# A change to a kernel

A Trainium2 kernel in raw Bass. Each change is traced through the code before it is run; then its result is given, and at the end why.

## The inputs

The reference program's inputs, by name, type and shape:

~~~text
L0_attn_x: float32 [1, 2048, 128]
L0_attn_in_proj_w: float32 [772, 128]
L0_attn_conv_w: float32 [512, 4]
L0_attn_conv_b: float32 [512]
L0_attn_dt_bias: float32 [4]
L0_attn_A_log: float32 [4]
L0_attn_D: float32 [4]
L0_attn_norm_w: float32 [256]
L0_attn_out_proj_w: float32 [128, 256]
L0_attn_ln_w: float32 [128]
L0_attn_ln_b: float32 [128]
L0_ffn_wqkv: float32 [2, 128, 1536]
L0_ffn_q_scale: float32 [2, 64]
L0_ffn_k_scale: float32 [2, 64]
L0_ffn_wo: float32 [2, 512, 128]
L0_ffn_ln_g: float32 [2, 128]
L0_ffn_ln_b: float32 [2, 128]
L0_ffn_w1: float32 [2, 128, 682]
L0_ffn_b1: float32 [2, 682]
L0_ffn_w2: float32 [2, 341, 128]
L0_ffn_b2: float32 [2, 128]
L1_attn_w_down_q: float32 [64, 128]
L1_attn_w_down_kv: float32 [64, 128]
L1_attn_w_up_q: float32 [1024, 64]
L1_attn_w_up_k: float32 [1024, 64]
L1_attn_w_up_v: float32 [1024, 64]
L1_attn_w_out: float32 [128, 1024]
L1_attn_ln_scale: float32 [128]
L1_attn_ln_bias: float32 [128]
L1_ffn_input_ids: int32 [2, 64]
L1_ffn_gate_w: float32 [16, 128]
L1_ffn_gate_b: float32 [16]
L1_ffn_w13: float32 [16, 128, 128]
L1_ffn_w2: float32 [16, 128, 64]
L1_ffn_w13_s: float32 [128, 128]
L1_ffn_w2_s: float32 [128, 64]
~~~

## The kernel

This version passes the check below. Parts that the changes do not touch are left out, as marked.

~~~python
import concourse.bass as bass
from concourse import mybir
from concourse.alu_op_type import AluOpType as ALU
from contextlib import ExitStack
import numpy as np
F32 = mybir.dt.float32
F32R = mybir.dt.float32r
BF16 = mybir.dt.bfloat16
ACT = mybir.ActivationFunctionType
AX = mybir.AxisListType
P = 128
D = 128
S = 2048
T = S // P
CH = 512
NC = S // CH
# ... lines 17 to 19 left out
        self.eng, self.sem, self.n = eng, sem, 0
# ... lines 21 to 24 left out
class Space:
    used = []
    def __init__(self, nc, name):
        self.nc, self.name, self.stack = nc, name, ExitStack()
# ... lines 29 to 33 left out
    def sb(self, name, shape, dt=F32):
        return self.stack.enter_context(self.nc.sbuf_tensor(f"{self.name}.{name}", shape, dt))
    def ps(self, name, shape, dt=F32):
        return self.stack.enter_context(self.nc.psum_tensor(f"{self.name}_{name}", shape, dt))
    def sem(self, name):
        holder = self.nc.semaphore(f"{self.name}_{name}")
        sem = holder.__enter__()
        Space.used.append((holder, sem))
        return sem
# ... lines 43 to 45 left out
        def _(pool):
            for _, sem in Space.used:
                pool.sem_clear(sem)
    while Space.used:
        Space.used.pop()[0].__exit__(None, None, None)
def normalise(nc, name, src, dst, scale=None, shift=None, residual=None):
# ... lines 52 to 88 left out
                def _(pool):
                    nc.gpsimd.tensor_tensor(residual[:], residual[:], shift.unsqueeze(1).broadcast_to([P, T, D]),
                                            ALU.add).then_inc(shifted, 1)
            @block.scalar
            def _(act):
                act.wait_ge(eps_ready, 1)
                act.wait_ge(var_ready, 1)
                nc.scalar.activation(spread[:], moments[:, :, 1], ACT.Sqrt,
                                     bias=eps[:, 0:1]).then_inc(std_ready, 1)
HEADS_S, HEAD_S, STATE = 4, 64, 128
# ... lines 99 to 101 left out
    ident, upto, after, ones = const["ident"], const["upto"], const["after"], const["ones"]
# ... lines 103 to 108 left out
        rows = sp.sb("rows", [P, 3 * HEADS_S + 2 * D])
# ... lines 110 to 115 left out
        w_loaded = sp.sem("w_loaded")
# ... lines 117 to 124 left out
            turn_done, xT_ready, pads = sa.sem("turn_done"), sa.sem("xT_ready"), sa.sem("pads")
# ... lines 126 to 129 left out
                def _(sync):
                    for dst, src in ((w_xbc, "w_xbc"), (w_zdt, "w_zdt"), (conv_w, "conv_w"), (conv_b, "conv_b"),
                                     (rows, "ss_rows"), (norm_w, "norm_w"), (w_out, "w_out_s")):
                        sync.dma_start(dst[:], dram[src]).then_inc(w_loaded, 16)
                @block.gpsimd
                def _(pool):
                    nc.gpsimd.memset(raw[:, :, 0:TAPS - 1], 0.0).then_inc(pads, 1)
# ... lines 137 to 214 left out
            sums = sb_.ps("sums", [P, CH])
# ... lines 216 to 243 left out
                def _(act):
                    nc.scalar.activation(a_exp[:], a_log, ACT.Exp).then_inc(d_a, 1)
                    act.wait_ge(d_v, 1)
                    nc.scalar.activation(e[:], size[:], ACT.Exp, scale=-1.0).then_inc(d_a, 1)
                    act.wait_ge(d_v, 2)
                    nc.scalar.activation(lu[:], u[:], ACT.Ln).then_inc(d_a, 1)
                    act.wait_ge(sums_done, 1)
                    nc.scalar.activation(grow[:], sums[:, 0:3 * HT].rearrange("p (k n) -> p k n", k=3), ACT.Exp)\
                        .then_inc(grown, 1)
                @block.tensor
                def _(pe):
                    pe.wait_ge(d_v, 3)
                    flat = decay[:].rearrange("p t h -> p (t h)")
                    for k, mask in enumerate((upto, after, ones)):
                        ins = nc.tensor.matmul(sums[:, k * HT:(k + 1) * HT], mask[:], flat, start=True, stop=True)
                    ins.then_inc(sums_done, 1)
# ... lines 260 to 395 left out
            m = {n: sd.sem(n) for n in ("turn_done", "yT_ready", "prod_done", "out_ready", "total_ready", "rms_ready",
                                        "order", "eps_ready", "sq")}
# ... lines 398 to 450 left out
HEADS_L, HEAD_L, WINDOW = 8, 64, 64
INNER_L = HEADS_L * HEAD_L
PAIRS = HEADS_L // 2
KEYS = WINDOW + P
# ... lines 455 to 465 left out
        loaded = sp.sem("loaded")
# ... lines 467 to 487 left out
        sums = s.ps("sums", [P, 1, CH])
        v_ps = s.ps("v_ps", [P, 1, CH])
        m = {n: s.sem(n) for n in ("turn_done", "low_ready", "high_ready", "zeroed", "proj_done", "square_ready",
                                   "cos_done", "sin_done", "rot_ready", "sums_done", "norms_ready", "v_done",
                                   "v_read", "unit_set", "ln_ready", "inv_ready", "coarse_ready", "parts_ready",
                                   "spread_done", "scaled")}
# ... lines 494 to 497 left out
            def _(sync):
                for d, n in ((wqkv, f"wqkv{layer}"), (wrot, f"wrot{layer}"), (scales, f"scales{layer}"),
                             (wo, f"wo{layer}")):
                    sync.dma_start(d[:], dram[n]).then_inc(loaded, 16)
# ... lines 502 to 621 left out
            def _(pool):
                for n in range(N):
                    c, f = divmod(n, F)
                    pool.wait_ge(m["cos_done"], n + 1)
                    pool.wait_ge(m["sin_done"], n + 1)
                    nc.gpsimd.tensor_tensor(qkT[:, f, cols(c)], rotated[:, n % 2], turned_by[:, n % 2], ALU.add)\
                        .then_inc(m["rot_ready"], 1)
def attend_local(nc, const, layer, band, qkT, v, wo, src, dst):
    ident = const["ident"]
    HH = HEADS_L // 2
    U = 2 * T
    W = 2 * P
    SCALE = 8.0
    with Space(nc, f"lt{layer}") as s:
        probs = s.sb("probs", [P, 2, HH, W])
        before = s.sb("before", [P, 2, HH * P])
# ... lines 638 to 651 left out
        with nc.Block() as block:
# ... lines 653 to 697 left out
                def output(t):
                    pe.wait_ge(m["oT_ready"], 2 * t + 2)
                    if t >= 1:
                        pe.wait_ge(m["added"], t)
                    for k in range(PAIRS):
                        ins = nc.tensor.matmul(prod[:, 0:D], qkT[:, k, t * P:(t + 1) * P], wo[:, k], start=(k == 0),
                                               stop=(k == PAIRS - 1))
                    ins.then_inc(m["prod_done"], 1)
# ... lines 706 to 745 left out
            def _(dve):
                nc.vector.memset(probs[:], 0.0).then_inc(m["zeroed"], 1)
                def biases(u):
                    dve.wait_ge(m["sim_done"], u + 1)
                    lo = first_key(u)
                    scores = sim[:, u % 2, :, 0:2 * KEYS].rearrange("p b (k n) -> p b k n", k=2)[:, :, :, lo:]
# ... lines 752 to 777 left out
                        nc.vector.tensor_tensor(dst[:, t], prod[:, 0:D], src[:, t], ALU.add).then_inc(m["added"], 1)
def feed_forward(nc, dram, const, layer, x):
    ident = const["ident"]
    with Space(nc, f"ff{layer}") as sp:
# ... lines 782 to 794 left out
        loaded = sp.sem("loaded")
        with Space(nc, f"fp{layer}") as s:
# ... lines 797 to 800 left out
            m = {n: s.sem(n) for n in ("turn_done", "hT_ready", "a_done", "g_done", "gelu_ready", "hidden_ready",
                                       "prod_done", "added", "biased", "half_ready", "eps_set", "stats_ready",
                                       "var_ready", "std_ready", "recip_ready", "h_ready")}
            shifted = [s.sem(f"shifted{g}") for g in range(NC)]
            with nc.Block() as block:
                @block.sync
                def _(sync):
                    half = slice(D // 2, D)
# ... lines 809 to 817 left out
                def _(pool):
                    nc.gpsimd.memset(h[0:1, 0, D // 2:D], 0.0)
                    nc.gpsimd.tensor_copy(h[:, :, 0:D // 2], x[:, :, 0:D // 2]).then_inc(m["half_ready"], 1)
                    pool.wait_ge(loaded, 5 * 16)
                    for g in range(NC):
                        pool.wait_ge(shifted[g], 32)
                    pool.wait_ge(m["half_ready"], 1)
                    nc.gpsimd.tensor_tensor(x[:], x[:], b2[:].unsqueeze(1).broadcast_to([P, T, D]), ALU.add)\
                        .then_inc(m["biased"], 1)
                @block.tensor
                def _(pe):
# ... lines 829 to 836 left out
                    def up(n):
# ... lines 838 to 877 left out
                def _(dve):
# ... lines 879 to 907 left out
                    def add(t):
                        dve.wait_ge(m["prod_done"], t + 1)
                        dve.wait_ge(m["biased"], 1)
                        nc.vector.tensor_tensor(x[:, t], x[:, t], prod[:, t % 2, 0:D], ALU.add).then_inc(m["added"], 1)
# ... lines 912 to 924 left out
def local_transformer(nc, dram, const, x, cur):
    with Space(nc, "lt") as sp:
        tables = {"cos": sp.sb("cos", [P, 2, S]), "sin": sp.sb("sin", [P, 2, S]),
# ... lines 928 to 930 left out
                  "loaded": nc.alloc_semaphore("tables_loaded"), "count": 3 * 16}
# ... lines 932 to 937 left out
                def _(sync):
                    for n in ("cos", "sin", "head_sum"):
                        sync.dma_start(tables[n][:], dram[n]).then_inc(tables["loaded"], 16)
                    sync.dma_start(band32[:], dram["band"]).then_inc(got, 16)
                    sync.dma_start(copy32[:], dram["head_copy"]).then_inc(got, 16)
                @block.vector
                def _(dve):
                    dve.wait_ge(got, 32)
                    nc.vector.tensor_copy(tables["band"][:], band32[:])
                    nc.vector.tensor_copy(tables["head_copy"][:], copy32[:])
        for layer in range(DEPTH):
            attention_layer(nc, dram, const, tables, layer, x if layer == 0 else cur, cur)
            clear_semaphores(nc)
        with nc.Block() as block:
            @block.vector
            def _(dve):
                nc.vector.tensor_tensor(x[:], x[:], cur[:], ALU.add)
# ... lines 955 to 976 stand in the diff
            w_down = s.sb("w_down", [P, 2 * LATENT])
# ... lines 978 to 992 stand in the diff
                    for d, n in ((norm, "g_norm"), (w_down, "w_down"), (w_v, "w_v"), (w_o, "w_o")):
# ... lines 994 to 1005 stand in the diff
                        if g >= 2:
                            pe.wait_ge(m["hT_ready"], g - 1)
                        for k in range(4):
                            ins = nc.tensor.transpose(turned[:, g % 2, k * P:(k + 1) * P], acc[:, 4 * g + k], ident[:])
                        ins.then_inc(m["turn_done"], 1)
                    pe.wait_ge(m["loaded"], 4 * 16)
                    for c_ in range(NC):
                        pe.wait_ge(m["hT_ready"], c_ + 1)
                        if c_ >= 2:
                            pe.wait_ge(m["c_ready"], c_ - 1)
                        nc.tensor.matmul(down[:, c_ % 2], w_down[:], hT[:, c_ * CH:(c_ + 1) * CH], start=True,
                                         stop=True).then_inc(m["down_done"], 1)
                    for t in range(T):
# ... lines 1019 to 1033 stand in the diff
                    for g in range(NC):
                        dve.wait_ge(m["turn_done"], g + 1)
# ... lines 1036 to 1107 stand in the diff
                dve.wait_ge(m["low_ready"], n)
            dst, table = ((by_cos, cos), (by_sin, sin))[swap]
            nc.vector.tensor_tensor(dst[:], side[:], table[:, bass.ds(chunk * CH, CH)], ALU.mult)\
                .then_inc(m["side_free"], 1)
        def part_of(kind, chunk, part, rows=slice(0, P)):
            return k_part[rows, part] if kind == 0 else q_pair[rows, part, bass.ds(chunk * CH, CH)]
        def piece_pool_add(pool, use, n):
            pool.wait_ge(m["side_free"], use + 2)
            nc.gpsimd.tensor_tensor(by_cos[:], by_cos[:], by_sin[:], ALU.add).then_inc(m["roped"], 1)
        def piece_act(act, kind, chunk, n, k_sent):
# ... lines 1118 to 1120 left out
            nc.scalar.activation(part_of(kind, chunk, 0), by_cos[:], ACT.Copy).then_inc(m["high_ready"], 1)
        def piece_pool_low(pool, kind, chunk, n):
            pool.wait_ge(m["high_ready"], n + 1)
            nc.gpsimd.tensor_tensor(part_of(kind, chunk, 1), by_cos[:], part_of(kind, chunk, 0).bitcast(F32),
                                    ALU.subtract).then_inc(m["low_ready"], 1)
        def send_k(sync, turn, chunk, n):
            sync.wait_ge(m["low_ready"], n + 1)
            for head in range(2):
# ... lines 1129 to 1193 stand in the diff
                    kind, c_ = n % 2, n // 2
                    dve.wait_ge(m["high_ready"], n + 1)
                    nc.vector.tensor_tensor(part_of(kind, c_, 1), cos_part[:, n % 2],
                                            part_of(kind, c_, 0).bitcast(F32), ALU.subtract)\
                        .then_inc(m["low_ready"], 1)
                dve.wait_ge(cos_loaded, 32)
                for n in range(PIECES):
                    c_ = n // 2
                    if n >= 2:
                        dve.wait_ge(m["low_ready"], n - 1)
                    for swap, (dst, table) in enumerate(((cos_part, cos), (sin_part, sin))):
                        use = 2 * n + swap
# ... lines 1206 to 1210 left out
                rest(PIECES - 1)
            @block.scalar
            def _(act):
                for n in range(PIECES):
                    kind, c_ = n % 2, n // 2
                    act.wait_ge(m["roped"], n + 1)
                    if kind == 0 and c_:
# ... lines 1218 to 1225 stand in the diff
            for b in range(4):
                if b == 2 and rest is not None:
                    pe.wait_ge(m["exp_done"], rest)
                for part in range(2):
                    ins = nc.tensor.matmul(score[:, b], q[:, part], k_of(b), start=(part == 0), stop=(part == 1))
                if b:
                    ins.then_inc(m["score_done"], 1)
        def row_max(dve, slot, before):
# ... lines 1234 to 1238 left out
            nc.vector.scalar_tensor_tensor(out=bias[:, slot:slot + 1], in0=most[:, slot, 0:1],
                                           scalar=most[:, slot, 1:2], in1=most[:, slot, 2:3], op0=ALU.min,
                                           op1=ALU.min).then_inc(m["bias_ready"], 1)
        def exps(act, slot, w, r, count):
            act.wait_ge(m["bias_ready"], count)
            for k in range(2):
                nc.scalar.activation(probs[:, slot, k * 2 * CH:(k + 1) * 2 * CH],
                                     score[:, 2 * k:2 * k + 2].rearrange("p b n -> p (b n)"), ACT.Exp,
# ... lines 1247 to 1273 stand in the diff
                .then_inc(m["sums_added"], 1)
# ... lines 1275 to 1291 stand in the diff
            @block.sync
            def _(sync):
# ... lines 1294 to 1333 stand in the diff
                        with pe.Fori(0, NC) as j:
                            for w in range(2):
                                U = 8 * g + 2 * j + w
# ... lines 1337 to 1353 stand in the diff
                                    scores(pe, q, k_of, 2 * G + 1, 2 * G + 2)
                                    def turn_group(k):
                                        pe.wait_ge(m["odd_copied" if k % 2 else "even_copied"], 2 * G + k // 2 + 1)
                                        for t in range(MERGED):
                                            ins = nc.tensor.transpose(turned[:, k % 2, t * P:(t + 1) * P],
                                                                      probs[:, r % 2, (MERGED * k + t) * P:
                                                                            (MERGED * k + t + 1) * P], ident[:])
                                        ins.then_inc(m["turn_done"], 1)
                                    turn_group(0)
                                    turn_group(1)
# ... lines 1364 to 1389 stand in the diff
                row_max(dve, 0, 0)
                with dve.Fori(0, PAIRS_G // 2) as i:
                    for turn in range(2):
                        g = 2 * i + turn
                        with dve.Fori(0, NC) as j:
                            for w in range(2):
                                U = 8 * g + 2 * j + w
                                for r in range(RT):
                                    G = 4 * U + r
                                    row_max(dve, (r + 1) % 2, 3 * G + 3)
# ... lines 1400 to 1417 stand in the diff
                act.sem_inc(m["mixed_ready"], 1)
                exps(act, 0, 0, 0, 1)
                with act.Fori(0, PAIRS_G // 2) as i:
                    for turn in range(2):
                        g = 2 * i + turn
                        with act.Fori(0, NC) as j:
                            for w in range(2):
                                U = 8 * g + 2 * j + w
                                for r in range(RT):
                                    G = 4 * U + r
                                    act.wait_ge(m["turn_done"], 4 * G + 2)
                                    nc.scalar.activation(*copied(w, r, 1), ACT.Copy).then_inc(m["odd_copied"], 1)
                                    exps(act, (r + 1) % 2, w if r < RT - 1 else 1 - w, (r + 1) % RT, G + 2)
                                    act.wait_ge(m["turn_done"], 4 * G + 4)
                                    nc.scalar.activation(*copied(w, r, 3), ACT.Copy).then_inc(m["odd_copied"], 1)
# ... lines 1433 to 1445 stand in the diff
GROUPS = EXPERTS // 2 + 1
def experts(nc, dram, const, x):
    ident = const["ident"]
    E = EXPERTS
    with Space(nc, "e") as sp:
        xT = sp.sb("xT", [P, S])
        w_gate = sp.sb("w_gate", [P, GROUPS, P])
        w_up = sp.sb("w_up", [P, GROUPS, P])
# ... lines 1454 to 1457 left out
        w_loaded = sp.sem("w_loaded")
        with Space(nc, "ea") as s:
            router = s.sb("router", [P, E])
            rows = s.sb("rows", [P, E])
# ... lines 1462 to 1464 left out
            score = s.sb("score", [P, T, E])
# ... lines 1466 to 1474 left out
            m = {n: s.sem(n) for n in ("loaded", "turn_done", "xT_ready", "score_done", "score_ready", "zeroed",
                                       "comb_ready", "comb_done", "order", "combT_ready", "high_ready")}
            with nc.Block() as block:
                @block.sync
                def _(sync):
                    for d, n in ((router, "router"), (rows, "router_bias"), (lower, "lower"), (copy32, "head_copy")):
                        sync.dma_start(d[:], dram[n]).then_inc(m["loaded"], 16)
                    for d, n in ((w_gate, "w_gate"), (w_up, "w_up_e"), (w_down, "w_down_e")):
                        sync.dma_start(d[:], dram[n]).then_inc(w_loaded, 16)
# ... lines 1484 to 1503 left out
                def _(act):
                    for g in range(NC):
                        act.wait_ge(m["turn_done"], g + 1)
                        nc.scalar.activation(xT[:, g * CH:(g + 1) * CH], turned[:, g % 2], ACT.Copy)\
                            .then_inc(m["xT_ready"], 1)
                    act.wait_ge(m["score_done"], 1)
                    nc.scalar.activation(score[:].rearrange("p t e -> p (t e)"), score_ps[:, 0:T * E], ACT.Sigmoid)\
                        .then_inc(m["score_ready"], 1)
                @block.gpsimd
                def _(pool):
                    nc.gpsimd.memset(comb[:], 0.0).then_inc(m["zeroed"], 1)
# ... lines 1515 to 1545 left out
                    nc.vector.tensor_copy(parts[:], combT[:]).then_inc(m["high_ready"], 1)
                    dve.wait_ge(m["high_ready"], 1)
                    nc.vector.tensor_tensor(parts[32:64], combT[32:64], parts[32:64].bitcast(F32), ALU.subtract)
        with Space(nc, "eb") as s:
# ... lines 1550 to 1557 left out
            with nc.Block() as block:
                @block.tensor
                def _(pe):
                    pe.wait_ge(w_loaded, 3 * 16)
                    def up(n):
                        c, g = divmod(n, GROUPS)
                        cols = slice(c * CH, (c + 1) * CH)
# ... lines 1565 to 1587 left out
                def _(act):
                    for n in range(NC * GROUPS):
                        act.wait_ge(m["g_done"], n + 1)
                        if n >= 2:
                            act.wait_ge(m["mult_done"], n - 1)
                        nc.scalar.activation(gated[:, n % 2], g_ps[:, n % 2], ACT.Silu).then_inc(m["silu_ready"], 1)
                @block.vector
                def _(dve):
# ... lines 1596 to 1611 left out
                    def add(t):
                        dve.wait_ge(m["prod_done"], t + 1)
                        nc.vector.tensor_tensor(x[:, t], x[:, t], prod[:, t % 2, 0:D], ALU.add).then_inc(m["added"], 1)
# ... lines 1615 to 1622 left out
def build(nc, dram, out, stages=4):
    with Space(nc, "top") as top:
# ... lines 1625 to 1627 left out
        const["x_loaded"], const["loaded"] = nc.alloc_semaphore("x_loaded"), nc.alloc_semaphore("consts_loaded")
# ... lines 1629 to 1633 left out
            def _(sync):
                sync.dma_start(x_tok[:], dram["x"].rearrange("(t p) d -> p t d", p=P)).then_inc(const["x_loaded"], 16)
                for n in ("ident", "upto", "after"):
                    sync.dma_start(const[n][:], dram[n]).then_inc(const["loaded"], 16)
            @block.vector
            def _(dve):
                nc.vector.memset(const["ones"][:], 1.0)
                dve.wait_ge(const["loaded"], const["count"])
                nc.vector.tensor_copy(const["ident16"][:], const["ident"][:])
# ... lines 1643 to 1654 left out
                def _(sync):
                    sync.dma_start(out.rearrange("(t p) d -> p t d", p=P), last[:]).then_inc(stored, 16)
                    sync.wait_ge(stored, 16)
def _layout(i):
    f = {k: np.asarray(v) for k, v in i.items()}
    a = {}
    def rows(*vs):
# ... lines 1662 to 1677 left out
    half = np.arange(0, HEAD_L, 2, dtype=np.float32)
# ... lines 1679 to 1696 left out
    swap = np.r_[HEAD_L // 2:HEAD_L, 0:HEAD_L // 2]
# ... lines 1698 to 1713 left out
    a["w_v"] = f["L1_attn_w_up_v"].reshape(PAIRS_G, P, LATENT).transpose(1, 0, 2)
    a["w_o"] = f["L1_attn_w_out"].T.reshape(PAIRS_G, P, D).transpose(1, 0, 2)
    order = np.r_[0:HEAD_G:2, 1:HEAD_G:2]
    turned = np.r_[1:HEAD_G:2, 0:HEAD_G:2]
    ups = []
    for name in ("L1_attn_w_up_q", "L1_attn_w_up_k"):
# ... lines 1720 to 1727 stand in the diff
    cos, sin = (np.concatenate([t(freqs), t(freqs)], 1)[:, ::2] for t in (np.cos, np.sin))
    a["g_cos"] = np.concatenate([cos.T] * 4).astype(np.float32)
    a["g_sin"] = np.concatenate([-sin.T, sin.T] * 2).astype(np.float32)
    a["router"] = f["L1_ffn_gate_w"].T
    a["router_bias"] = rows(f["L1_ffn_gate_b"])
    e = np.arange(EXPERTS)
# ... lines 1734 to 1741 left out
def kernel(**inputs):
# ... lines 1743 to 1748 left out
    dram = {n: nc.dram_tensor(n, a.shape, _mybir.dt.from_np(a.dtype), kind="ExternalInput").ap()
# ... lines 1750 to 1754 left out
~~~

## The check

Each version is built for the chip and then run in the instruction-level simulator with its race detector on. The run must end, and the outputs must be finite and agree with the reference within bounds. A version can fail by a data race, a semaphore race, a deadlock, NaN or inf, wrong values, a read of memory that it has not written, or a refusal by the build. The simulator fills memory that was never written with NaN and refuses most reads of bytes that still belong to an earlier tile.

## Change 1, to the kernel above

~~~diff
--- before.py
+++ after.py
@@ -955,22 +955,20 @@
     normalise(nc, "n1", x, x)
 HEADS_G, HEAD_G, LATENT = 16, 64, 64
 PAIRS_G = HEADS_G // 2
-IW = 2 * P
-UNITS = S // IW
+QW = 4 * P
+UNITS = HEADS_G * NC
 RT = 4
-LATE = 2 * (IW // P)
 MERGED = 4
 def latent_attention(nc, dram, const, x, acc):
     ident = const["ident"]
     spare = x[:].rearrange("p t d -> p (t d)")
     values = spare[:, 0:T * LATENT].rearrange("p (t c) -> p t c", c=LATENT)
-    mixers = spare[:, T * LATENT:2 * T * LATENT].rearrange("p (g n) -> p g n", n=D)
     with Space(nc, "g") as sp:
-        c_q = sp.sb("c_q", [P, S], F32R)
-        c_k = sp.sb("c_k", [P, S], F32R)
+        c = sp.sb("c", [P, S])
         cos = sp.sb("cos", [P, S])
         sin = sp.sb("sin", [P, S])
-        cos_loaded, stacked = sp.sem("cos_loaded"), sp.sem("stacked")
+        mixers = sp.sb("mixers", [P, 2 + HEADS_G, D])
+        cos_loaded = sp.sem("cos_loaded")
         normalise(nc, "gn", x, acc)
         with Space(nc, "ga") as s:
             norm = s.sb("norm", [P, 2])
@@ -978,15 +976,12 @@
             w_v = s.sb("w_v", [P, PAIRS_G, LATENT])
             w_o = s.sb("w_o", [P, PAIRS_G, D])
             hT = s.sb("hT", [P, S])
-            c = s.sb("c", [P, S])
-            high = s.sb("high", [P, S], F32R)
-            low = s.sb("low", [P, S], F32R)
             turned = s.ps("turned", [P, 2, CH])
             down = s.ps("down", [P, 2, CH])
             v_ps = s.ps("v_ps", [P, 2, CH])
             m_ps = s.ps("m_ps", [P, 2, CH])
-            m = {n: s.sem(n) for n in ("loaded", "turn_done", "hT_ready", "down_done", "c_ready", "high_ready",
-                                       "low_ready", "v_done", "m_done", "copied")}
+            m = {n: s.sem(n) for n in ("loaded", "turn_done", "hT_ready", "down_done", "c_ready", "v_done", "m_done",
+                                       "doubled", "copied")}
             with nc.Block() as block:
                 @block.sync
                 def _(sync):
@@ -994,12 +989,6 @@
                         sync.dma_start(d[:], dram[n]).then_inc(m["loaded"], 16)
                     sync.dma_start(cos[:], dram["g_cos"]).then_inc(cos_loaded, 16)
                     sync.dma_start(sin[:], dram["g_sin"]).then_inc(cos_loaded, 16)
-                    sync.wait_ge(m["high_ready"], NC)
-                    sync.wait_ge(m["low_ready"], NC)
-                    for stack, rows in ((c_q, slice(0, 64)), (c_k, slice(64, P))):
-                        for half, part in ((slice(0, 64), high), (slice(64, P), low)):
-                            sync.dma_start(stack[half].bitcast(F32), part[rows].bitcast(F32)).then_inc(stacked, 16)
-                    sync.wait_ge(stacked, 4 * 16)
                 @block.tensor
                 def _(pe):
                     for g in range(NC):
@@ -1019,15 +1008,16 @@
                         ins = nc.tensor.matmul(v_ps[:, t // 8, (t % 8) * LATENT:(t % 8 + 1) * LATENT],
                                                hT[:, t * P:(t + 1) * P], w_down[:, LATENT:], start=True, stop=True)
                     ins.then_inc(m["v_done"], 1)
-                    for g in range(PAIRS_G):
-                        for h in range(2):
-                            rows = slice(h * 64, h * 64 + 64)
-                            ins = nc.tensor.matmul(m_ps[rows, h, (g % 4) * P:(g % 4 + 1) * P], w_v[rows, g],
-                                                   w_o[rows, g], start=True, stop=True)
-                        if g % 4 == 3:
-                            ins.then_inc(m["m_done"], 1)
-                            if g == 3:
-                                pe.wait_ge(m["copied"], 2)
+                    for k in range(2):
+                        if k:
+                            pe.wait_ge(m["copied"], 2)
+                        for h in range(8 * k, 8 * k + 8):
+                            rows = slice(h % 2 * 64, h % 2 * 64 + 64)
+                            at = h // 2 % 4
+                            for half in range(2):
+                                ins = nc.tensor.matmul(m_ps[half * 64:half * 64 + 64, h % 2, at * P:(at + 1) * P],
+                                                       w_v[rows, h // 2], w_o[rows, h // 2], start=True, stop=True)
+                        ins.then_inc(m["m_done"], 1)
                 @block.vector
                 def _(dve):
                     dve.wait_ge(m["loaded"], 4 * 16)
@@ -1036,72 +1026,56 @@
                         nc.vector.tensor_scalar(hT[:, g * CH:(g + 1) * CH], turned[:, g % 2], norm[:, 0:1],
                                                 norm[:, 1:2], ALU.mult, ALU.add).then_inc(m["hT_ready"], 1)
                     dve.wait_ge(m["turn_done"], NC)
-                    nc.vector.tensor_scalar(acc[:, LATE:T], x[:, 0:T - LATE], 2.0, None, ALU.mult)
-                    nc.vector.tensor_scalar(acc[:, 0:LATE], x[:, T - LATE:T], 2.0, None, ALU.mult).then_inc(m["copied"], 1)
+                    nc.vector.tensor_scalar(acc[:], x[:], 2.0, None, ALU.mult).then_inc(m["doubled"], 1)
                     for c_ in range(NC):
                         cols = slice(c_ * CH, (c_ + 1) * CH)
                         dve.wait_ge(m["down_done"], c_ + 1)
                         nc.vector.tensor_scalar(c[0:64, cols], down[0:64, c_ % 2], 0.125, None, ALU.mult)
                         nc.vector.tensor_copy(c[64:P, cols], down[64:P, c_ % 2]).then_inc(m["c_ready"], 1)
                     dve.wait_ge(m["v_done"], 1)
-                    dve.wait_ge(m["copied"], 1)
+                    dve.wait_ge(m["doubled"], 1)
                     nc.vector.tensor_copy(values.rearrange("p (b t) c -> p b (t c)", b=2), v_ps[:])
+                    by_head = mixers[:, 2:].rearrange("p (g h) n -> p h g n", h=2)
                     for k in range(2):
                         dve.wait_ge(m["m_done"], k + 1)
                         for h in range(2):
-                            rows = slice(h * 64, h * 64 + 64)
-                            ins = nc.vector.tensor_copy(mixers[rows, 4 * k:4 * k + 4],
-                                                        m_ps[rows, h].rearrange("p (g n) -> p g n", n=D))
-                        ins.then_inc(m["copied"], 1)
-                @block.scalar
-                def _(act):
-                    for c_ in range(NC):
-                        cols = slice(c_ * CH, (c_ + 1) * CH)
-                        act.wait_ge(m["c_ready"], c_ + 1)
-                        nc.scalar.activation(high[:, cols], c[:, cols], ACT.Copy).then_inc(m["high_ready"], 1)
+                            nc.vector.tensor_copy(by_head[:, h, 4 * k:4 * k + 4],
+                                                  m_ps[:, h].rearrange("p (g n) -> p g n", n=D)).then_inc(m["copied"], 1)
                 @block.gpsimd
                 def _(pool):
-                    for c_ in range(NC):
-                        cols = slice(c_ * CH, (c_ + 1) * CH)
-                        pool.wait_ge(m["high_ready"], c_ + 1)
-                        nc.gpsimd.tensor_tensor(low[:, cols], c[:, cols], high[:, cols].bitcast(F32), ALU.subtract)\
-                            .then_inc(m["low_ready"], 1)
+                    nc.gpsimd.memset(mixers[:, 0:2], 0.0)
         keys = sp.sb("keys", [P, 2, 2, S], F32R)
         q_pair = sp.sb("q_pair", [P, 2, S], F32R)
-        q_unit = sp.sb("q_unit", [P, 2, 2, 2, IW], F32R)
-        w_raw = sp.sb("w_raw", [P, 4 * P])
-        w_up = sp.sb("w_up", [P, 2, 2, 4 * P], F32R)
+        q_unit = sp.sb("q_unit", [P, 2, 2, QW], F32R)
+        w_up = sp.sb("w_up", [P, 2, 4 * P])
         by_cos = sp.sb("by_cos", [P, CH])
         by_sin = sp.sb("by_sin", [P, CH])
         k_part = sp.sb("k_part", [P, 2, CH], F32R)
         probs = sp.sb("probs", [P, 2, S])
-        probsT = sp.sb("probsT", [P, 2, 2, T, IW])
+        probsT = sp.sb("probsT", [P, 2, T, QW])
         most = sp.sb("most", [P, 2, 3])
         bias = sp.sb("bias", [P, 2])
         sums = sp.sb("sums", [P, 2, RT, 2])
         recip = sp.sb("recip", [P, RT])
-        mixed = sp.sb("mixed", [P, 2, IW])
-        mixer = sp.sb("mixer", [P, D])
-        zero = sp.sb("zero", [P, 1])
+        mixed = sp.sb("mixed", [P, QW])
         score = sp.ps("score", [P, 4, CH])
         turned = sp.ps("turned", [P, 2, CH])
         mix_ps = sp.ps("mix_ps", [P, CH])
         side = sp.ps("side", [P, CH])
         m = {n: sp.sem("m_" + n) for n in
-             ("w_loaded", "w_ready", "side_full", "side_free", "roped", "high_ready", "low_ready", "k_loaded",
-              "q_loaded0", "q_loaded1", "zeroed", "score_done", "bias_ready", "exp_done", "turn_done", "even_copied",
-              "odd_copied", "mix_done", "mixed_ready", "mixer_ready", "maxes", "sums_added", "added")}
+             ("w_loaded0", "w_loaded1", "side_full", "side_free", "roped", "high_ready", "low_ready", "k_loaded",
+              "q_loaded0", "q_loaded1", "score_done", "bias_ready", "exp_done", "turn_done", "even_copied",
+              "odd_copied", "mix_done", "mixed_ready", "maxes", "sums_added", "added")}
         q_loaded = [m["q_loaded0"], m["q_loaded1"]]
+        w_loaded = [m["w_loaded0"], m["w_loaded1"]]
         PIECES = 2 * NC
         SIDE0 = 2 * PIECES
-        def piece_pe(pe, pair, kind, chunk, swap, use):
+        def projected(out, turn, kind, swap, cols):
+            at = ((2, 3), (0, 1))[kind][swap]
+            return nc.tensor.matmul(out, w_up[:, turn, at * P:(at + 1) * P], c[:, cols], start=True, stop=True)
+        def piece_pe(pe, turn, kind, chunk, swap, use):
             pe.wait_ge(m["side_free"], use)
-            src = (c_k, c_q)[kind]
-            at = ((2, 3), (0, 1))[kind][swap]
-            for part in range(2):
-                ins = nc.tensor.matmul(side[:], w_up[:, pair, part, at * P:(at + 1) * P],
-                                       src[:, bass.ds(chunk * CH, CH)], start=(part == 0), stop=(part == 1))
-            ins.then_inc(m["side_full"], 1)
+            projected(side[:], turn, kind, swap, bass.ds(chunk * CH, CH)).then_inc(m["side_full"], 1)
         def piece_dve(dve, chunk, swap, use, n):
             dve.wait_ge(m["side_full"], use + 1)
             if not swap:
@@ -1129,65 +1103,47 @@
                 for part in range(2):
                     sync.dma_start(keys[part * 64:(part + 1) * 64, turn, head, bass.ds(chunk * CH, CH)].bitcast(F32),
                                    k_part[head * 64:(head + 1) * 64, part].bitcast(F32)).then_inc(m["k_loaded"], 16)
-        def send_q(sync, w, chunk):
-            for head in range(2):
-                for half in range(2):
-                    sync.dma_start(q_unit[half * 64:(half + 1) * 64, w, head].bitcast(F32),
-                                   q_pair[head * 64:(head + 1) * 64, :, bass.ds(chunk * IW, IW)].bitcast(F32))\
-                        .then_inc(q_loaded[w], 16)
-        def load_w(sync, pair):
-            sync.dma_start(w_raw[:], dram["w_up"][bass.ds(pair, 1), :, :].rearrange("a p n -> (a p) n"))\
-                .then_inc(m["w_loaded"], 16)
-        def split_w(pool, turn, count):
-            pool.wait_ge(m["w_loaded"], 16 * count)
-            nc.gpsimd.tensor_tensor(w_up[:, turn, 0], w_raw[:], zero[:].broadcast_to([P, 4 * P]), ALU.add)\
-                .then_inc(m["w_ready"], 1)
-            pool.wait_ge(m["w_ready"], 2 * count - 1)
-            nc.gpsimd.tensor_tensor(w_up[:, turn, 1], w_raw[:], w_up[:, turn, 0].bitcast(F32), ALU.subtract)\
-                .then_inc(m["w_ready"], 1)
+        def send_q(sync, head, chunk):
+            for half in range(2):
+                sync.dma_start(q_unit[half * 64:(half + 1) * 64, head].bitcast(F32),
+                               q_pair[head * 64:(head + 1) * 64, :, bass.ds(chunk * QW, QW)].bitcast(F32))\
+                    .then_inc(q_loaded[head], 16)
+        def load_w(sync, turn, pair):
+            sync.dma_start(w_up[:, turn], dram["w_up"][bass.ds(pair, 1), :, :].rearrange("a p n -> (a p) n"))\
+                .then_inc(w_loaded[turn], 16)
         cos_part = probs[:, 0, 0:2 * CH].rearrange("p (a n) -> p a n", a=2)
         sin_part = probs[:, 1, 0:2 * CH].rearrange("p (a n) -> p a n", a=2)
         with nc.Block() as block:
             @block.sync
             def _(sync):
-                load_w(sync, 0)
-                sync.wait_ge(m["w_ready"], 2)
-                load_w(sync, 1)
+                load_w(sync, 0, 0)
+                load_w(sync, 1, 1)
                 for c_ in range(NC):
                     send_k(sync, 0, c_, 2 * c_)
                 sync.wait_ge(m["low_ready"], PIECES)
                 for w in range(2):
-                    send_q(sync, w, w)
+                    send_q(sync, w, 0)
             @block.gpsimd
             def _(pool):
-                nc.gpsimd.memset(zero[:], 0.0).then_inc(m["zeroed"], 1)
-                pool.wait_ge(m["zeroed"], 1)
-                split_w(pool, 0, 1)
                 for n in range(PIECES):
                     pool.wait_ge(m["side_free"], 2 * n + 2)
                     nc.gpsimd.tensor_tensor(cos_part[:, n % 2], cos_part[:, n % 2], sin_part[:, n % 2], ALU.add)\
                         .then_inc(m["roped"], 1)
-                split_w(pool, 1, 2)
                 nc.gpsimd.memset(mixed[:], 0.0)
-                nc.gpsimd.memset(mixer[:], 0.0)
                 nc.gpsimd.memset(probsT[:, 1], 0.0)
                 nc.gpsimd.memset(sums[:], 1.0)
                 nc.gpsimd.memset(recip[:], 1.0)
             @block.tensor
             def _(pe):
-                pe.wait_ge(m["w_ready"], 2)
+                pe.wait_ge(w_loaded[0], 16)
                 for n in range(PIECES):
                     kind, c_ = n % 2, n // 2
                     for swap in range(2):
                         use = 2 * n + swap
                         if use >= 4:
                             pe.wait_ge(m["side_free"], use - 3)
-                        at = ((2, 3), (0, 1))[kind][swap]
-                        for part in range(2):
-                            ins = nc.tensor.matmul(score[:, use % 4], w_up[:, 0, part, at * P:(at + 1) * P],
-                                                   (c_k, c_q)[kind][:, c_ * CH:(c_ + 1) * CH], start=(part == 0),
-                                                   stop=(part == 1))
-                        ins.then_inc(m["side_full"], 1)
+                        projected(score[:, use % 4], 0, kind, swap, slice(c_ * CH, (c_ + 1) * CH))\
+                            .then_inc(m["side_full"], 1)
             @block.vector
             def _(dve):
                 def rest(n):
@@ -1218,8 +1174,6 @@
                         act.wait_ge(m["k_loaded"], 64 * c_)
                     nc.scalar.activation(part_of(kind, c_, 0), cos_part[:, n % 2], ACT.Copy)\
                         .then_inc(m["high_ready"], 1)
-        def rows_of(r):
-            return r // 2, r % 2
         def scores(pe, q, k_of, first, rest):
             if first is not None:
                 pe.wait_ge(m["exp_done"], first)
@@ -1247,27 +1201,21 @@
                                      bias=bias[:, slot:slot + 1],
                                      accum_out=sums[:, w, r, k:k + 1]).then_inc(m["exp_done"], 1)
         def copied(w, r, q):
-            head, tile = rows_of(r)
-            return (probsT[:, w, head, MERGED * q:MERGED * (q + 1), tile * P:(tile + 1) * P],
+            return (probsT[:, w, MERGED * q:MERGED * (q + 1), r * P:(r + 1) * P],
                     turned[:, q % 2].rearrange("p (t n) -> p t n", n=P))
         def mix(pe, w, tiles):
             for t in tiles:
-                for head in range(2):
-                    ins = nc.tensor.matmul(mix_ps[head * 64:(head + 1) * 64, 0:IW], values[:, t],
-                                           probsT[:, w, head, t], start=(t == 0), stop=(t == T - 1))
+                half = slice(t % 2 * 64, t % 2 * 64 + 64)
+                ins = nc.tensor.matmul(mix_ps[half], values[:, t], probsT[:, w, t], start=(t < 2), stop=(t >= T - 2))
             if T - 1 in tiles:
                 ins.then_inc(m["mix_done"], 1)
         def take_mixed(act, count):
             act.wait_ge(m["mix_done"], count)
-            for head in range(2):
-                rows = slice(head * 64, (head + 1) * 64)
-                ins = nc.scalar.activation(mixed[rows, head], mix_ps[rows, 0:IW], ACT.Copy)
-            ins.then_inc(m["mixed_ready"], 1)
-        def output(pe):
+            nc.scalar.activation(mixed[:], mix_ps[:], ACT.Copy).then_inc(m["mixed_ready"], 1)
+        def output(pe, mixer):
             for r in range(RT):
-                head, tile = rows_of(r)
-                ins = nc.tensor.matmul(side[:, r * D:(r + 1) * D], mixed[:, head, tile * P:(tile + 1) * P], mixer[:],
-                                       start=True, stop=True)
+                ins = nc.tensor.matmul(side[:, r * D:(r + 1) * D], mixed[:, r * P:(r + 1) * P], mixer, start=True,
+                                       stop=True)
             ins.then_inc(m["side_full"], 1)
         def reciprocals(dve, w, U):
             nc.vector.tensor_tensor(recip[:], sums[:, w, :, 0], sums[:, w, :, 1], ALU.add)\
@@ -1275,17 +1223,14 @@
             dve.wait_ge(m["sums_added"], 2 * U + 1)
             nc.vector.reciprocal(recip[:], recip[:]).then_inc(m["sums_added"], 1)
             dve.wait_ge(m["sums_added"], 2 * U + 2)
-        def add_output(dve, U, slot, full):
+        def add_output(dve, chunk, full):
             dve.wait_ge(m["side_full"], full)
             for r in range(RT):
-                _, tile = rows_of(r)
-                if r == 2:
-                    dve.wait_ge(m["added"], 3 * U + 2)
-                a = acc[:, bass.ds(2 * slot + tile, 1)].rearrange("p a d -> p (a d)")
+                a = acc[:, bass.ds(4 * chunk + r, 1)].rearrange("p a d -> p (a d)")
                 nc.vector.scalar_tensor_tensor(out=a, in0=side[:, r * D:(r + 1) * D], scalar=recip[:, r:r + 1], in1=a,
                                                op0=ALU.mult, op1=ALU.add)\
                     .then_inc(m["side_free"] if r == RT - 1 else m["added"], 1)
-        MIXED_AT = (range(0, 3), range(3, 6), range(6, 10), range(10, T))
+        MIXED_AT = (range(0, 4), range(4, 6), range(6, 10), range(10, T))
         KTURN = 2 * S
         kflat = keys[:].rearrange("p a h n -> p (a h n)")
         with nc.Block() as block:
@@ -1294,40 +1239,33 @@
                 with sync.Fori(0, PAIRS_G // 2) as i:
                     for turn in range(2):
                         g = 2 * i + turn
-                        sync.wait_ge(m["w_ready"], 2 * g + 4)
-                        load_w(sync, g + 2)
+                        sync.wait_ge(m["side_full"], SIDE0 + 24 * g)
+                        load_w(sync, turn, g + 2)
                         with sync.Fori(0, NC) as j:
                             for w in range(2):
                                 U = 8 * g + 2 * j + w
                                 if w == 0:
                                     send_k(sync, 1 - turn, j, PIECES + U)
                                 sync.wait_ge(m["score_done"], 12 * U + 12)
-                                send_q(sync, w, (2 * j + w + 2) % UNITS)
-                sync.wait_ge(q_loaded[0], 64 * (4 * PAIRS_G + 1))
-                sync.wait_ge(q_loaded[1], 64 * (4 * PAIRS_G + 1))
+                                send_q(sync, w, (j + 1) % NC)
+                for w in range(2):
+                    sync.wait_ge(q_loaded[w], 32 * (4 * PAIRS_G + 1))
+                    sync.wait_ge(w_loaded[w], 16 * (PAIRS_G // 2 + 1))
             @block.gpsimd
             def _(pool):
-                pool.sem_inc(m["mixer_ready"], 1)
                 with pool.Fori(0, PAIRS_G // 2) as i:
                     for turn in range(2):
                         g = 2 * i + turn
-                        pool.wait_ge(m["side_full"], SIDE0 + 24 * g)
-                        split_w(pool, turn, g + 3)
                         with pool.Fori(0, NC) as j:
                             for w in range(2):
                                 U = 8 * g + 2 * j + w
                                 piece_pool_add(pool, SIDE0 + 3 * U + 1, PIECES + U)
                                 piece_pool_low(pool, w, j, PIECES + U)
-                                if w == 1:
-                                    pool.wait_ge(m["side_full"], SIDE0 + 3 * U + 1)
-                                    pool.wait_ge(m["side_full"], SIDE0)
-                                    nc.gpsimd.tensor_copy(mixer[:], mixers[:, bass.ds(g, 1)]
-                                                          .rearrange("p a n -> p (a n)")).then_inc(m["mixer_ready"], 1)
             @block.tensor
             def _(pe):
-                pe.wait_ge(q_loaded[0], 64)
+                pe.wait_ge(q_loaded[0], 32)
                 pe.wait_ge(m["k_loaded"], 256)
-                scores(pe, q_unit[:, 0, 0, :, 0:P], lambda b: keys[:, 0, 0, b * CH:(b + 1) * CH], None, None)
+                scores(pe, q_unit[:, 0, :, 0:P], lambda b: keys[:, 0, 0, b * CH:(b + 1) * CH], None, None)
                 with pe.Fori(0, PAIRS_G // 2) as i:
                     for turn in range(2):
                         g = 2 * i + turn
@@ -1337,17 +1275,16 @@
                                 for r in range(RT):
                                     G = 4 * U + r
                                     if r < RT - 1:
-                                        head, tile = rows_of(r + 1)
-                                        q = q_unit[:, w, head, :, tile * P:(tile + 1) * P]
-                                        k_of = lambda b, head=head: keys[:, turn, head, b * CH:(b + 1) * CH]
+                                        q = q_unit[:, w, :, (r + 1) * P:(r + 2) * P]
+                                        k_of = lambda b: keys[:, turn, w, b * CH:(b + 1) * CH]
                                     else:
-                                        q = q_unit[:, 1 - w, 0, :, 0:P]
+                                        q = q_unit[:, 1 - w, :, 0:P]
                                         if w == 0:
-                                            pe.wait_ge(q_loaded[1], 64 * (4 * g + j + 1))
-                                            k_of = lambda b: keys[:, turn, 0, b * CH:(b + 1) * CH]
+                                            pe.wait_ge(q_loaded[1], 32 * (4 * g + j + 1))
+                                            k_of = lambda b: keys[:, turn, 1, b * CH:(b + 1) * CH]
                                         else:
                                             last = (j + 1) // NC
-                                            pe.wait_ge(q_loaded[0], 64 * (4 * g + j + 2))
+                                            pe.wait_ge(q_loaded[0], 32 * (4 * g + j + 2))
                                             pe.wait_ge(m["k_loaded"], 256 * (g + 1 + last))
                                             base = last * KTURN if turn == 0 else last * -KTURN + KTURN
                                             k_of = lambda b, base=base: kflat[:, bass.ds(base + b * CH, CH)]
@@ -1364,26 +1301,24 @@
                                     if r == 0:
                                         pe.wait_ge(m["side_free"], SIDE0 + 3 * U)
                                         pe.wait_ge(m["mixed_ready"], U + 1)
-                                        if w == 0:
-                                            pe.wait_ge(m["mixer_ready"], 4 * g + j + 1)
-                                        output(pe)
+                                        slot = 2 * g + 2 * ((j + 3) // NC) + w
+                                        output(pe, mixers[:, bass.ds(slot, 1)].rearrange("p a n -> p (a n)"))
                                     mix(pe, 1 - w, MIXED_AT[r])
                                     if r in (1, 2):
-                                        pe.wait_ge(m["w_ready"], 2 * g + 4)
+                                        if r == 1:
+                                            pe.wait_ge(w_loaded[1 - turn], 16 * (i + 1 + turn))
                                         piece_pe(pe, 1 - turn, w, j, r - 1, SIDE0 + 3 * U + r)
                                     turn_group(2)
                                     turn_group(3)
-                UL = PAIRS_G * UNITS
-                pe.wait_ge(m["side_free"], SIDE0 + 3 * UL)
-                pe.wait_ge(m["mixed_ready"], UL + 1)
-                pe.wait_ge(m["mixer_ready"], NC * PAIRS_G + 1)
-                output(pe)
-                pe.wait_ge(m["even_copied"], 8 * UL + 1)
-                pe.wait_ge(m["odd_copied"], 8 * UL + 1)
+                pe.wait_ge(m["side_free"], SIDE0 + 3 * UNITS)
+                pe.wait_ge(m["mixed_ready"], UNITS + 1)
+                output(pe, mixers[:, HEADS_G])
+                pe.wait_ge(m["even_copied"], 8 * UNITS + 1)
+                pe.wait_ge(m["odd_copied"], 8 * UNITS + 1)
                 mix(pe, 1, range(T))
-                pe.wait_ge(m["mixed_ready"], UL + 2)
-                pe.wait_ge(m["side_free"], SIDE0 + 3 * UL + 1)
-                output(pe)
+                pe.wait_ge(m["mixed_ready"], UNITS + 2)
+                pe.wait_ge(m["side_free"], SIDE0 + 3 * UNITS + 1)
+                output(pe, mixers[:, HEADS_G + 1])
             @block.vector
             def _(dve):
                 dve.sem_inc(m["even_copied"], 1)
@@ -1400,18 +1335,18 @@
                                     dve.wait_ge(m["turn_done"], 4 * G + 1)
                                     nc.vector.tensor_copy(*copied(w, r, 0)).then_inc(m["even_copied"], 1)
                                     if r == 0:
-                                        add_output(dve, U, 2 * j + w, SIDE0 + 3 * U + 1)
+                                        add_output(dve, (j + 3) % NC, SIDE0 + 3 * U + 1)
                                     if r in (1, 2):
                                         piece_dve(dve, j, r - 1, SIDE0 + 3 * U + r, PIECES + U)
                                     if r == 1:
                                         reciprocals(dve, 1 - w, U)
                                     dve.wait_ge(m["turn_done"], 4 * G + 3)
                                     nc.vector.tensor_copy(*copied(w, r, 2)).then_inc(m["even_copied"], 1)
-                UL = PAIRS_G * UNITS
-                add_output(dve, UL, 0, SIDE0 + 3 * UL + 1)
-                dve.wait_ge(m["side_free"], SIDE0 + 3 * UL + 1)
-                reciprocals(dve, 1, UL)
-                add_output(dve, UL + 1, 1, SIDE0 + 3 * UL + 2)
+                add_output(dve, NC - 1, SIDE0 + 3 * UNITS + 1)
+                dve.wait_ge(m["side_free"], SIDE0 + 3 * UNITS + 1)
+                reciprocals(dve, 1, UNITS)
+                dve.wait_ge(m["added"], 3 * UNITS + 3)
+                add_output(dve, NC - 1, SIDE0 + 3 * UNITS + 2)
             @block.scalar
             def _(act):
                 act.sem_inc(m["odd_copied"], 1)
@@ -1433,13 +1368,8 @@
                                     if r == 3:
                                         piece_act(act, w, j, PIECES + U, 64 * (4 * (g + 1) + j))
                                         take_mixed(act, U + 1)
-                take_mixed(act, PAIRS_G * UNITS + 1)
-    with nc.Block() as block:
-        @block.vector
-        def _(dve):
-            nc.vector.tensor_copy(x[:, 0:T - LATE], acc[:, LATE:T])
-            nc.vector.tensor_copy(x[:, T - LATE:T], acc[:, 0:LATE])
-    normalise(nc, "n2", x, x)
+                take_mixed(act, UNITS + 1)
+    normalise(nc, "n2", acc, x)
     clear_semaphores(nc)
 EXPERTS, TOP, HID_E = 16, 4, 64
 ROUTE = 2.5
@@ -1720,8 +1650,9 @@
         w = f[name].reshape(PAIRS_G, 2, HEAD_G, LATENT)
         for o in (order, turned):
             ups.append(w[:, :, o].reshape(PAIRS_G, P, LATENT).transpose(0, 2, 1))
-    up = np.concatenate(ups, 2)
-    up = np.concatenate([up, up], 1)
+    up = np.zeros((PAIRS_G, P, 4 * P), np.float32)
+    up[:, 0:64, 0:2 * P] = np.concatenate(ups[:2], 2)
+    up[:, 64:P, 2 * P:] = np.concatenate(ups[2:], 2)
     a["w_up"] = np.concatenate([up, up[:2]])
     inv = 1.0 / 10000.0 ** (np.arange(0, HEAD_G, 2, dtype=np.float32) / HEAD_G)
     freqs = np.outer(np.arange(S, dtype=np.float32), inv)
~~~

### Trace

1. The hunks in order.
 - Constants: `IW`, `LATE` go; `QW = 512`, `UNITS = 16 * 4 = 64`.
 - `c_q`, `c_k` become one F32 `c`; `mixers` gets its own `[P, 18, D]` tile; `stacked` goes.
 - ga: high/low split and stacking DMAs go; `m_ps` receives each head on both partition halves; `doubled` is new; `copied` counts 4.
 - ga vector/scalar/pool: unrotated doubling, `by_head` copies, a memset of `mixers[:, 0:2]`.
 - Tiles: `q_unit`, `w_up`, `probsT`, `mixed` reshaped; `w_raw`, `mixer`, `zero` go. Semaphores `w_loaded0/1` replace `w_ready`.
 - Helpers: `projected`, `send_q`, `load_w`, `copied`, `mix`, `take_mixed`, `output`, `add_output`, `MIXED_AT`.
 - Main loop: a unit is now one head by 512 queries; tails and final waits are rewritten.
 - End: `normalise(nc, "n2", acc, x)`. Layout: `w_up` zero-padded.

2. Space. The main phase loses `c_q`/`c_k` (16 KiB), `w_raw` 2, half of `w_up` 4, `mixer` 0.5, and gains `c` 8 and `mixers` 9. `probsT` stays 2*16*512*4 = 64 KiB and `q_unit` 8 KiB. The total falls. PSUM tiles are unchanged.

3. ga doubling. `acc` is read by the transposes and overwritten by `acc[:] = 2 * x` after `dve.wait_ge(m["turn_done"], NC)`. `values` overwrites part of `x` only after `dve.wait_ge(m["doubled"], 1)`. Both orders hold.

4. `m_ps`. Do two row tiles meet in one bank? Head h takes operand rows `h % 2 * 64` and bank `h % 2`, so each bank has a single row tile. For k=0, `at` is 0..3. Each of the two vector copies increments `copied`, and PE waits for 2 before k=1. `m_done` comes from the last matmul, and the skill page on TensorE says MATMULs complete in program order. Copies go to `mixers[:, 2:]`, slot 2+h; the pool memset touches only slots 0 and 1. The block end precedes their readers.

5. Projection operands. `up[:, 0:64, 0:2P]` holds both q forms and `up[:, 64:P, 2P:]` both k forms. `c[0:64]` is the scaled q latent and `c[64:P]` the k latent. `at` = 0,1 for q and 2,3 for k. The zero rows remove the other latent. Both operands are F32, the output is 512 columns, and ten pair entries cover `g + 2` up to 9.

6. Weight slots. At i=0, turn=0 the pieces use slot 1 and wait 16, supplied by the first block. At turn=1 they use slot 0 and wait 32: the prologue load plus the load at g=0. At i=3, turn=1 the wait is 80: one prologue load and four loop loads. Is a slot overwritten while in use? `load_w(turn, g + 2)` waits `side_full >= 16 + 24g`, all uses through pair iteration g-1, including the last reader of slot `turn`. That point also lies after PE's wait on the earlier load, so two loads never share a count. The final wait, 16*5, agrees.

7. q sends. A send is two DMAs, 32. At g=0, j=0, w=0, r=3 PE wants `q_loaded[1] >= 32`: prologue. At w=1 it wants `q_loaded[0] >= 64`: the send after `score_done >= 12`. Scores for unit 0 are groups 0..3, three increments each, 12 exactly, reached at r=2. The last sends bring 32*33, the closing wait.

8. Is `q_pair` right at send time? Kind 1 pieces replace chunk j at unit (j,1). Chunk j+1 is sent during j, before replacement, and PE has waited for both heads' sends before it issues the r=1 piece of (j+1,1); the activation follows that through `side_full`, `side_free` and `roped`. At j=3 chunk 0 is sent; it was replaced at (0,1), and sync has waited `low_ready` for `PIECES + 8g + 6` in `send_k`. The new pair's q is delivered.

9. Keys. Within a unit `keys[:, turn, w]`; for w=0, r=3 head 1; for w=1, r=3 the base selects head 0 of the same pair, or of the other turn when j=3, after `k_loaded >= 256*(g+2)`. The keys of turn `1 - turn` are rewritten only after `low_ready` of a piece that PE issued past their last scores. No cyclic wait: `send_k` at (3,0) needs pieces of that unit's r=1,2, while PE waits at (3,1), r=3.

10. `mix`. Even t accumulates on partitions 0:64 and odd t on 64:128, starting at t=0 and 1, ending at 14 and 15. These are two open groups in one bank; the PSUM page of the Trainium skill says groups in different quadrants are independent. Tiles are complete: before the mix, `turn_group(0)` and `turn_group(1)` waited `even_copied` and `odd_copied` at 2G+1, all copies of the preceding unit. Overwriting `probsT[:, w]` at the next unit waits for a transpose behind that mix.

11. `mixed`. At unit U, `mixed_ready >= U + 1` gives the copy taken in U-1, which holds unit U-2. `take_mixed` waits `mix_done >= U + 1`, behind `output` on PE, so `mixed` is not overwritten early; `mix_ps` is kept by PE's `mixed_ready` wait ahead of the next mix. Both mixer halves carry the same head matrix, so the contraction adds even and odd partial sums.

12. Slots. U=0: j=0, slot 0, zeros. U=2: j=1, slot 2, head 0, chunk `(1+3)%4 = 0`. U=8: g=1, j=0, slot 2, head 0, chunk 3. U=63: slot 17, head 15, chunk 2. The tails use slots 16 and 17, chunk 3. All match U-2.

13. `recip`. At r=1 of U it takes sums of U-1 and is used at r=0 of U+1, whose output is U-1. The tail computes unit 63's from `sums[:, 1]`.

14. Suspicion: units U and U+1 now add into the same `acc` tiles, and the wait on `added` left the loop. Is the second read ordered? The r=3 add increments `side_free` to 16+3U+1; VectorE is strict FIFO, so that follows the three earlier adds. PE waits exactly that value in `piece_pe` at r=1, then increments `side_full`, on which `piece_dve` waits in the same unit. This precedes the add of U+1. At U=0: 17 frees, PE's use 17, DVE waits 18. The skill page's warning about same-engine reads needs a semaphore, and this chain is one. In the tail `added >= 195` = 3*65 is reachable, beside the `side_free` wait.

15. Ends. `mixed_ready` ends at 1+65, `UNITS + 2`; `even_copied` is 8*64+1. `normalise` takes a separate source and destination, as in `gn`. No printed line names a removed tile or semaphore; lines left out were not touched.

16. The riskiest new access is the repeated `acc` tile of consecutive heads, closed by `pe.wait_ge(m["side_free"], use)` with `dve.wait_ge(m["side_full"], use + 1)`. Next is `q_pair` reuse, closed by the `q_loaded` waits. No fault was found, so the forecast is a pass, with the left-out lines as residual risk.

Verdict before the run: it passes the check (chance of passing: 85 in 100).

### Result

The version passed the check. It also gave the right result on a Trainium2 chip.

## Why change 1 passed

A near version failed with a data race:

~~~text
PsumBankConflict: PSUM bank conflict (core 0): PE WRITE(ga_m_ps) and the earlier PE WRITE(ga_m_ps) both use PSUM bank 6, partitions 0-31, and nothing orders them: the earlier instruction is PE instruction #2344 and engine PE is only synchronized with PE instructions through #2325. PSUM collision: two Tensor Engine matmuls from different row tiles (stationary operands at SBUF partitions 0 and 64, tiling mode 64x64) write the same PSUM bank quadrant (partitions 0-63 and 0-63) without ordering. The PE array runs different row tiles of one tiling mode concurrently; on trn2 this is NRT error 1004 (PSUM_COLLISION) at 4 or more fp32 columns per matmul and silently wrong sums at 1-2 columns.
[cut]
~~~

From that version to this one:

~~~diff
--- before.py
+++ after.py
@@ -1009,11 +1009,12 @@
                                                hT[:, t * P:(t + 1) * P], w_down[:, LATENT:], start=True, stop=True)
                     ins.then_inc(m["v_done"], 1)
-                    for k in range(4):
-                        if k >= 2:
-                            pe.wait_ge(m["copied"], k - 1)
-                        for h in range(4 * k, 4 * k + 4):
+                    for k in range(2):
+                        if k:
+                            pe.wait_ge(m["copied"], 2)
+                        for h in range(8 * k, 8 * k + 8):
                             rows = slice(h % 2 * 64, h % 2 * 64 + 64)
+                            at = h // 2 % 4
                             for half in range(2):
-                                ins = nc.tensor.matmul(m_ps[half * 64:half * 64 + 64, k % 2, h % 4 * P:(h % 4 + 1) * P],
+                                ins = nc.tensor.matmul(m_ps[half * 64:half * 64 + 64, h % 2, at * P:(at + 1) * P],
                                                        w_v[rows, h // 2], w_o[rows, h // 2], start=True, stop=True)
                         ins.then_inc(m["m_done"], 1)
@@ -1035,8 +1036,10 @@
                     dve.wait_ge(m["doubled"], 1)
                     nc.vector.tensor_copy(values.rearrange("p (b t) c -> p b (t c)", b=2), v_ps[:])
-                    for k in range(4):
+                    by_head = mixers[:, 2:].rearrange("p (g h) n -> p h g n", h=2)
+                    for k in range(2):
                         dve.wait_ge(m["m_done"], k + 1)
-                        nc.vector.tensor_copy(mixers[:, 2 + 4 * k:6 + 4 * k],
-                                              m_ps[:, k % 2].rearrange("p (h n) -> p h n", n=D)).then_inc(m["copied"], 1)
+                        for h in range(2):
+                            nc.vector.tensor_copy(by_head[:, h, 4 * k:4 * k + 4],
+                                                  m_ps[:, h].rearrange("p (g n) -> p g n", n=D)).then_inc(m["copied"], 1)
                 @block.gpsimd
                 def _(pool):
~~~

The easiest place to break was the pair-mixer product in `ga`. Its operands sit at `rows = slice(h % 2 * 64, h % 2 * 64 + 64)`, so even heads use the row tile at partition 0 and odd heads the one at 64. Both halves of every head are now written, so both row tiles write partitions 0-63 and 64-127. The line that keeps them apart is `m_ps[half * 64:half * 64 + 64, h % 2, at * P:(at + 1) * P]`: bank index and row tile are both `h % 2`, so a bank only ever sees one row tile.

The near version wrote `m_ps[..., k % 2, h % 4 * P:...]`. Heads 0 to 3 then shared one bank while their row tile alternated. The message reports this: operands at partitions 0 and 64, both writing partitions 0-63 of bank 6, unordered. The pair is likely the `half` 0 matmuls of two heads of different parity. Their columns differ, which does not help.

The deciding rule is in the message and in the Trainium skill's PSUM page: different row tiles of one tiling mode may not write one bank quadrant at once, and queue order does not prevent it. The kernel before the change also kept each row tile in its own bank, with `m_ps[rows, h, ...]`. The vector copies follow through `by_head`, and `pe.wait_ge(m["copied"], 2)` covers both banks before reuse.

The trace in hindsight. Step 4 decided it: "each bank has a single row tile" is exactly what the near version lacked. Step 16 ranks the repeated `acc` tiles and `q_pair` as riskiest instead, though both chains recount: side uses 17 and 18 at U=0, `added` 195, `q_loaded` 32*33. The weight count of 80, the slots 0, 2, 2 and 17, and `mixed_ready` 66 also agree with the code. Step 8 leans on waits in `piece_act` that are partly left out, and step 15 on the unseen body of `normalise`. The passing runs give the right values with both.

To carry over. When a change writes a matmul result to more partition halves or regroups it over PSUM banks, list for each bank quadrant the start partition of every stationary operand; two different row tiles of one tiling mode must not both write there without real ordering, even with disjoint columns.
